# A change to a kernel

A Trainium2 kernel in raw Bass. Each change is traced through the code before it is run; then its result is given, and at the end why.

## The inputs

From the reference program:

~~~python
kernel_name = 'mk_vit_tower_d1_tok_img768_r4_cad461'
~~~

The reference program's inputs, by name, type and shape:

~~~text
x: float32 [64, 3, 96, 96]
L0_tok_ln1_g: float32 [768]
L0_tok_ln1_b: float32 [768]
L0_tok_W_lin: float32 [768, 192]
L0_tok_b_lin: float32 [192]
L0_tok_ln2_g: float32 [192]
L0_tok_ln2_b: float32 [192]
L0_tok_pos_embedding: float32 [1, 37, 192]
L0_tok_cls_token: float32 [1, 1, 192]
L0_attn_Wq: float32 [192, 512]
L0_attn_Wk: float32 [192, 512]
L0_attn_Wv: float32 [192, 768]
L0_attn_Wrk: float32 [32, 512]
L0_attn_r_w_bias: float32 [8, 64]
L0_attn_r_r_bias: float32 [8, 64]
L0_attn_Wo: float32 [768, 192]
L0_attn_bo: float32 [192]
L0_ffn_Wg: float32 [192, 8]
L0_ffn_W1: float32 [8, 192, 768]
L0_ffn_b1: float32 [8, 768]
L0_ffn_W2: float32 [8, 768, 192]
L0_ffn_b2: float32 [8, 192]
~~~

## The kernel

This version passes the check below. Parts that the changes do not touch are left out, as marked.

~~~python
from contextlib import ExitStack
import numpy as np
import concourse.bass as bass
from concourse import mybir
F32 = mybir.dt.float32
BF16 = mybir.dt.bfloat16
F32R = mybir.dt.float32r
I32 = mybir.dt.int32
ALU = mybir.AluOpType
ACT = mybir.ActivationFunctionType
AX = mybir.AxisListType
B, C, IMG, PATCH = 64, 3, 96, 16
NH = IMG // PATCH
D = 192
T = NH * NH + 1
H, K, V, F = 8, 64, 96, 32
R = 2 * T - 1
E, HID = 8, 4 * D
CAP = int(1.25 * B * T * 2 / E)
EPS = 1e-5
IPG = 3
G = IPG * T
NG = -(-B // IPG)
STEPS = NG // 2
ROWS = NG * G
LAST = B * T - (NG - 1) * G
G2 = 2 * G
KD = D // 2
HB = H // 2
WIDE = 640
SKEW = WIDE - 1
REL_IMG = T * SKEW
SPLIT = 96
PD = C * PATCH * PATCH
PC = PD // 128
XF = NH * PD
TAIL = 4
XW = D + TAIL
NT = -(-CAP // 128)
HALF = CAP // 2
HC = HID // 128
NQKV = 2 * H * K + H * V
HIGH_BY_DVE = (1, 3)
N_EARLY, N_CONST, N_QKV, N_AW = 5, 18, 12, 7
UNITS = NH * NH // 2
NF = NH // 2
N_FILL = 2
BY_ACT = ((10, 14), (14, NG))
ND = BY_ACT[0][0]
RANKED = [0, 1, 5, 6, 2, 3, 7, 4, 8, 9, 10]
SLOTS_AFTER = {2: (0,), 4: (1,), 5: (2, 3), 7: (4,), 8: (5,), 9: (6,)}
OWN_BEFORE = {0: (0, 4), 4: (10, 14), 5: (4, 10), 8: (14, NG)}
HALF_ULP = 2.0 ** -25
BIG = 1.0e6
assert NG % 2 == 0 and 36 * WIDE + H * R <= REL_IMG
BLOCKS = ((0, 0), (0, 1), (0, 2), (1, 0), (1, 1))
def head_at(j):
    return j % HB * 2 + j // HB
def is_step(s, n):
    return isinstance(s, int) and s == n
def tile_rows(i):
    return min(128, CAP - 128 * i)
def build(nc, x, ln1_g, ln1_b, W_lin, b_lin, ln2_g, ln2_b, pos_embedding, cls_token,
          Wq, Wk, Wv, Wrk, r_w_bias, r_r_bias, Wo, bo, Wg, W1, b1, W2, b2,
          c_ident, c_block, c_ind, c_pos, c_iota, c_upper, c_real, c_tok, c_blank, out):
    h_dram = nc.dram_tensor("h_tokens", [ROWS, D], F32).ap()
    rel_dram = nc.dram_tensor("rel_scores", [NG * IPG * REL_IMG + WIDE], F32).ap()
    xbuf = nc.dram_tensor("routed_rows", [E * CAP, XW], F32).ap()
    with ExitStack() as ctx:
        def sb(name, shape, dt=F32):
            return ctx.enter_context(nc.sbuf_tensor(name, shape, dt))
        phase = ctx.enter_context(ExitStack())
        def early(name, shape, dt=F32):
            return phase.enter_context(nc.sbuf_tensor(name, shape, dt))
        def sem(name):
            return ctx.enter_context(nc.semaphore(name))
        PS = ctx.enter_context(nc.psum_tensor("PS", [128, 8, 512], F32))
        ident = sb("ident", [128, 128])
        eidx = sb("eidx", [128, E])
        one_row = sb("one_row", [1, 128])
        h_all = sb("h_all", [G, NG + 2, D])
        b1s = sb("b1s", [128, 2, HC])
        b2r = sb("b2r", [1, 2, D])
        first = sb("first", [128, 2, NT])
        wsel = sb("wsel", [128, 2, NT])
        wtmp = sb("wtmp", [128, 2, NT])
        dsti = sb("dsti", [128, 2, NT], I32)
        wh = early("wh", [128, 3, NQKV], F32R)
        wl = early("wl", [128, 2, NQKV], F32R)
        wide = early("wide", [128, (NH // 2) * XF])
        block = early("block", [G, G])
        ind = early("ind", [G, IPG])
        pos_f = early("pos_f", [F, R])
        iota8 = early("iota8", [G, 2, E])
        upper = early("upper", [G, G])
# ... lines 96 to 115 left out
        def carve(memory):
            at = [0]
            def piece(parts, n, dt=F32):
                words = n if dt is F32 else n // 2
                a, at[0] = at[0], at[0] + words
                assert at[0] <= memory.shape[1]
                v = memory[0:parts, a:a + words]
                return v if dt is F32 else v.bitcast(dt)
            return piece
# ... lines 125 to 194 left out
        narrow = narrow_stage.enter_context(nc.sbuf_tensor("narrow", [128, 60 * D], F32))
# ... lines 196 to 206 left out
        before = [piece(G, ROWS, BF16).rearrange("p (i n) -> p i n", i=NG) for _ in range(2)]
        sgn[0] = piece(G, lot_size[0] * ROWS, BF16).rearrange("p (j i n) -> p j i n", j=lot_size[0], i=NG)
        narrow_stage.close()
        woh = early("woh", [128, HC, D], F32R)
        wol = early("wol", [128, HC, D], F32R)
        oTh = early("oTh", [128, 2, HC * G], F32R)
        oTl = early("oTl", [128, 2, HC * G], F32R)
        phase.close()
        w1r = sb("w1r", [128, 3, HID])
        w2r = sb("w2r", [128, HC, D])
        xe = sb("xe", [128, 2, NT, XW])
        w1h = sb("w1h", [128, 3, HID], F32R)
        w1l = sb("w1l", [128, 2, HID], F32R)
        w2hl = sb("w2hl", [128, HC, 2, D], F32R)
        b2hl = sb("b2hl", [1, 2, D], F32R)
        onesr = sb("onesr", [1, 128], F32R)
        xeT = sb("xeT", [128, 3, CAP], F32R)
        hTh = sb("hTh", [128, HC, CAP], F32R)
        hTl = sb("hTl", [128, HC, CAP], F32R)
        hf = sb("hf", [128, 2, CAP])
        ye = sb("ye", [128, 2, NT, D])
        acc = sb("acc", [128, 2, NT, D])
        s_const = sem("const_loaded")
        s_early = sem("tok_weights_loaded")
        s_x = [[sem(f"x_loaded{j}_{f}") for f in range(2)] for j in range(NH // 2)]
        s_aw = sem("attn_weights_loaded")
        s_set = sem("memsets_done")
        s_setv = sem("dve_consts_done")
# ... lines 235 to 306 left out
        s_pb = sem("prio_rows_ready")
        s_bef = sem("before_ready")
        s_cnt = sem("before_counted")
        s_nudge = sem("nudged_prios_ready")
        s_sgn = sem("signs_ready")
        s_own = sem("own_tiles_ready")
        s_pba = sem("prio_rows_ready_act")
        s_xe0 = sem("expert_rows_cleared")
        s_slot = sem("slots_ready")
        s_sct = sem("rows_scattered")
        s_ex = [sem(f"expert_rows_loaded{p}") for p in range(2)]
        s_eb = [sem(f"expert_biases_loaded{p}") for p in range(2)]
        s_w1r = sem("w1_loaded")
        s_w2r = sem("w2_loaded")
        s_w1h = sem("w1_high")
        s_w1l = sem("w1_low")
        s_w2h = sem("w2_high")
        s_w2l = sem("w2_low")
        s_xep = sem("xeT_psum")
        s_xeh = sem("xeT_high")
        s_xel = sem("xeT_low")
        s_hp = sem("hidden_psum")
        s_hg = sem("hidden_ready")
        s_hl = sem("hidden_low_ready")
        s_yp = sem("y_psum")
# ... lines 332 to 337 left out
        s_out = sem("out_started")
        def bc(ap, shape):
            return ap.to_broadcast(shape)
        def heads(bank, n):
            return PS[0:G, bank:bank + 2, :].rearrange("p a (h t) -> p (a h) t", h=HB)[:, :, 0:n]
        def hidden_bank(c):
            return 2 + 2 * (c % 3)
        def both_banks(bank):
            return PS[:, bank:bank + 2, :].rearrange("p a n -> p (a n)")[:, 0:CAP]
        blk = ctx.enter_context(nc.Block())
        @blk.sync
        def _(sp):
            def load_x(j):
                for f in range(2):
                    for u in range(2):
                        sp.dma_start(wide[64 * u:64 * u + 64, j * XF + f * (XF // 2):j * XF + (f + 1) * (XF // 2)],
                                     x[2 * j + u][:, f * (XF // 2):(f + 1) * (XF // 2)]).then_inc(s_x[j][f], 16)
# ... lines 355 to 369 left out
            sp.dma_start(blank[:, :], c_blank).then_inc(s_const, 16)
            sp.dma_start(g2B[:, :], bc(row(ln2_g), [128, D])).then_inc(s_const, 16)
            sp.dma_start(b2B[:, :], bc(row(ln2_b), [128, D])).then_inc(s_const, 16)
            for n in range(NH):
                src = pos_embedding[0, 1 + n * NH:1 + (n + 1) * NH, :].rearrange("(a t) d -> a (t d)", a=1)
                sp.dma_start(posB[64 * (n % 2):64 * (n % 2) + 64, n // 2, :],
                             bc(src, [64, NH * D])).then_inc(s_const, 16)
            sp.dma_start(clsB[:, 0, :], bc(cls_token[0], [64, D])).then_inc(s_const, 16)
            sp.dma_start(clsB[:, 1, :], bc(pos_embedding[0, 0:1, :], [64, D])).then_inc(s_const, 16)
            load_x(2)
            sp.dma_start(wrk[:, :], Wrk).then_inc(s_aw, 16)
            sp.dma_start(rwb[:, :], r_w_bias).then_inc(s_aw, 16)
            sp.dma_start(rrb[:, :], r_r_bias).then_inc(s_aw, 16)
            sp.dma_start(wo[:, :, :], Wo.rearrange("(c p) d -> p c d", p=128)).then_inc(s_aw, 16)
            sp.dma_start(boB[:, :], bc(row(bo), [G, D])).then_inc(s_aw, 16)
            sp.dma_start(wg[:, :, :], Wg.rearrange("(k p) n -> p k n", k=2)).then_inc(s_aw, 16)
            sp.dma_start(tok[:, :], c_tok).then_inc(s_aw, 16)
# ... lines 387 to 389 left out
            sp.dma_start(xbuf[0:n0].rearrange("(p n) w -> p n w", p=128),
                         bc(blank[:, :].rearrange("p (a w) -> p a w", a=1), [128, n0 // 128, XW])).then_inc(s_fill, 16)
            sp.dma_start(xbuf[n0:E * CAP], blank[0:E * CAP - n0, :]).then_inc(s_fill, 16)
            hv = h_dram[0:B * T, :].rearrange("(b t) d -> b t d", t=T)
            for j in range(NH // 2):
# ... lines 395 to 404 left out
                if j == 0:
# ... lines 406 to 411 left out
                    for W in (Wq, Wk, Wv):
                        n = W.shape[1]
                        for p0, b_, r0, rows_ in ((0, 0, 0, 128), (0, 1, 0, 64), (64, 1, 128, 64), (0, 2, 64, 128)):
                            sp.dma_start(wraw[p0:p0 + rows_, b_, at:at + n], W[r0:r0 + rows_]).then_inc(s_qkv, 16)
                        at += n
            for j in range(NH // 2):
# ... lines 418 to 423 left out
            def rows_of(start, n, pitch):
                return rel_dram[bass.ds(start, n * pitch)].rearrange("(p w) -> p w", w=pitch)[:, 0:H * R]
# ... lines 426 to 445 left out
            def load_w1(e):
                w = W1[bass.ds(e, 1)]
                half = w.rearrange("a (c p) n -> p (a c) n", p=64)
                sp.dma_start(w1r[:, 0, :], w.rearrange("a d n -> d (a n)")[0:128]).then_inc(s_w1r, 16)
                sp.dma_start(w1r[0:64, 1, :], half[:, 0, :]).then_inc(s_w1r, 16)
                sp.dma_start(w1r[64:128, 1, :], half[:, 2, :]).then_inc(s_w1r, 16)
                sp.dma_start(w1r[:, 2, :], w.rearrange("a d n -> d (a n)")[64:192]).then_inc(s_w1r, 16)
            def load_w2(e):
                sp.dma_start(w2r[:, :, :], W2[bass.ds(e, 1)].rearrange("a (c p) d -> p (a c) d", p=128)
                             ).then_inc(s_w2r, 16)
            def load_biases(e, p):
                sp.dma_start(b1s[:, p], b1[bass.ds(e, 1)].rearrange("a p c -> p (a c)")).then_inc(s_eb[p], 16)
                sp.dma_start(b2r[:, p], b2[bass.ds(e, 1)]).then_inc(s_eb[p], 16)
            def load_rows(e, p):
                full = CAP // 128
                sp.dma_start(xe[:, p, 0:full],
                             xbuf[bass.ds(e * CAP, full * 128)].rearrange("(n q) w -> q n w", q=128)
                             ).then_inc(s_ex[p], 16)
                sp.dma_start(xe[0:CAP - full * 128, p, full],
                             xbuf[bass.ds(e * CAP + full * 128, CAP - full * 128)]).then_inc(s_ex[p], 16)
            for g in range(2):
                sp.wait_ge(s_h1[g], STEPS)
            og = out[0:(NG - 1) * G].rearrange("(g p) d -> p g d", p=G)
            for p0, p1 in ((0, SPLIT), (SPLIT, G)):
                sp.dma_start(og[p0:p1], h_all[p0:p1, 0:NG - 1]).then_inc(s_out, 16)
# ... lines 471 to 480 left out
            def load_next(e, p, more):
                sp.wait_ge(s_w1h, e)
                sp.wait_ge(s_w1l, e)
                load_w1(e)
                sp.wait_ge(s_w2h, e)
                sp.wait_ge(s_w2l, e)
                load_w2(e)
                if more:
                    sp.wait_ge(s_di, e)
                    sp.wait_ge(s_xep, e)
                    load_rows(e + 1, 1 - p)
                    sp.wait_ge(s_hg, e * HC)
                    sp.wait_ge(s_w2l, e)
                    load_biases(e + 1, 1 - p)
            load_next(1, 1, True)
            with sp.Fori(1, E // 2 - 1) as i:
                load_next(i * 2, 0, True)
                load_next(i * 2 + 1, 1, True)
            load_next(E - 2, 0, True)
            load_next(E - 1, 1, False)
            sp.wait_ge(s_fill, 16 * N_FILL)
            sp.wait_ge(s_ys, 16 * NT * E)
        @blk.tensor
        def _(pe):
            pe.wait_ge(s_early, 16 * N_EARLY)
# ... lines 506 to 511 left out
            def tok_transpose(u):
                j, w = units[u]
                if w % (NH // 2) == 0:
                    pe.wait_ge(s_x[j][w // (NH // 2)], 32)
                if u >= 2:
                    pe.wait_ge(s_tTa, u - 1)
                for c in range(PC):
                    last = pe.transpose(PS[:, 2 * (u % 2) + c // 3, 128 * (c % 3):128 * (c % 3) + 128],
                                        xv[:, j, w, 128 * c:128 * c + 128], ident[:, :])
                last.then_inc(s_tT, 1)
            def tok_product(u):
                pe.wait_ge(s_tTa, u + 1)
                if u == 3:
                    pe.wait_ge(s_cb, 1)
                if u >= 4:
                    pe.wait_ge(s_tze, u - 3)
                for c in range(PC):
                    last = pe.matmul(PS[:, 4 + u % 4, 0:D], xTt[:, u % 2, c, :], W_cen[:, c, :],
                                     start=(c == 0), stop=(c == PC - 1))
                last.then_inc(s_tz, 1)
            tok_transpose(0)
            for c in range(PC):
                pe.matmul(PS[:, 7, 0:D], bc(bb1[:, c:c + 1], [128, 128]), W_raw[:, c, :], start=(c == 0), stop=False)
            pe.matmul(PS[:, 7, 0:D], ones[0:1, :], blin[:, :], start=False, stop=True).then_inc(s_brow, 1)
            pe.wait_ge(s_wc, 1)
            for u in range(len(units)):
# ... lines 538 to 547 left out
            def rows_transposed(s):
                pe.wait_ge(s_xn, s + 1)
                if not is_step(s, 0):
                    pe.wait_ge(s_v[1], s)
                for g in range(2):
                    for k in range(2):
                        last = pe.transpose(PS[:, 2, k * G2 + g * G:k * G2 + (g + 1) * G],
                                            xn[:, g, k * 64:k * 64 + 128], ident[0:G, 0:G])
                last.then_inc(s_xTp, 1)
            def project(m2, w0, bank, done):
                for m in (2 * m2, 2 * m2 + 1):
                    for nth, (w, b_) in enumerate(BLOCKS):
                        lhsT = (wh, wl)[w][:, b_, w0 + m * 128:w0 + (m + 1) * 128]
                        last = pe.matmul(PS[:, bank, (m % 2) * G2:(m % 2 + 1) * G2], lhsT, xT[:, b_, :],
                                         start=(nth == 0 and m % 2 == 0), stop=(nth == len(BLOCKS) - 1),
                                         skip_group_check=True)
                last.then_inc(done, 1)
            def relative(g):
                for h in range(H):
                    q0 = 64 * (h % 2)
                    last = pe.matmul(PS[0:G, (6, 0)[g] + h % 2, (h // 2) * R:(h // 2 + 1) * R],
                                     qr[q0:q0 + 64, h // 2, g * G:(g + 1) * G], rk[q0:q0 + 64, h // 2, :],
                                     start=(h // 2 == 0), stop=True, skip_group_check=True)
                last.then_inc(s_rp[g], 1)
            def probs_transposed(g):
                for j in range(H):
                    last = pe.transpose(heads(4 - 2 * g, G)[:, j, :], pb[:, g, j * G:(j + 1) * G], ident[0:G, 0:G])
                last.then_inc(s_ptp[g], 1)
            def probs_values(g):
                for j in range(H):
                    h = head_at(j)
                    last = pe.matmul(heads(4 - 2 * g, V)[:, j, :],
                                     pT[:, g, j * G:(j + 1) * G], v_sb[:, g, h * V:(h + 1) * V],
                                     start=(j % HB == 0), stop=True, skip_group_check=True)
                last.then_inc(s_op[g], 1)
            def outputs_transposed(g):
                for c in range(HC):
                    last = pe.transpose(PS[:, (6, 4)[g] + c // 3, (c % 3) * G:(c % 3 + 1) * G],
                                        o_sb[:, g, c * 128:(c + 1) * 128], ident[0:G, 0:G])
                last.then_inc(s_otp[g], 1)
            def output_product(g):
                for c in range(HC):
                    at = slice(c * G, (c + 1) * G)
                    pe.matmul(PS[0:G, g, 0:D], oTh[:, g, at], woh[:, c, :], start=(c == 0), stop=False)
                    pe.matmul(PS[0:G, g, 0:D], oTh[:, g, at], wol[:, c, :], start=False, stop=False)
                    last = pe.matmul(PS[0:G, g, 0:D], oTl[:, g, at], woh[:, c, :], start=False, stop=(c == HC - 1))
                last.then_inc(s_wop[g], 1)
            def values(g):
                for n in range(2):
                    at = 2 * H * K + n * HB * V
                    for nth, (w, b_) in enumerate(BLOCKS):
                        last = pe.matmul(PS[0:G, 2 * g + n, 0:HB * V], xT[:, b_, g * G:(g + 1) * G],
                                         (wh, wl)[w][:, b_, at:at + HB * V],
                                         start=(nth == 0), stop=(nth == len(BLOCKS) - 1))
                last.then_inc(s_vp[g], 1)
            def content(g):
                for h in range(H):
                    q0 = 64 * (h % 2)
                    last = pe.matmul(heads(4 + 2 * g, G)[:, h % 2 * HB + h // 2, :],
                                     qw[q0:q0 + 64, h // 2, g * G:(g + 1) * G],
                                     kT[q0:q0 + 64, h // 2, g * G:(g + 1) * G],
                                     start=(h // 2 == 0), stop=True, skip_group_check=True)
                last.then_inc(s_sp[g], 1)
            def gate_rows(s):
                for g in range(2):
                    pe.wait_ge(s_xr[g], s + 1)
                    for k in range(2):
                        last = pe.transpose(PS[0:KD, 3, k * G2 + g * G:k * G2 + (g + 1) * G],
                                            xn2[:, g, k * KD:(k + 1) * KD], ident[0:G, 0:G])
                last.then_inc(s_xrp, 1)
            def gate(s):
                pe.wait_ge(s_xrT, s + 1)
                for g in range(2):
                    for k in range(2):
                        last = pe.matmul(PS[0:G, 3, g * E:(g + 1) * E], xnT[:, k, g * G:(g + 1) * G], wg[:, k, :],
                                         start=(g == 0 and k == 0), stop=(k == 1), skip_group_check=True)
                last.then_inc(s_lp, 1)
# ... lines 625 to 729 left out
            for nth, j in enumerate(2 * q + a for q in RANKED for a in range(2)):
# ... lines 731 to 734 left out
                else:
                    pe.wait_ge(s_sgn, lot[0] + 1)
                pe.wait_ge(s_own, [a <= j < b_ for a, b_ in OWN_BEFORE.values()].index(True) + 1)
                if nth % 2 == 0 and nth >= 4:
                    pe.wait_ge(s_slot, nth // 2 - 1)
# ... lines 740 to 751 left out
            def expert_rows(e, p, i2, e_before=None):
                pe.wait_ge(s_ex[p], i2 * 32 + 32)
                for k in range(2):
                    if k == 1 and e_before is not None:
                        pe.wait_ge(s_hg, e_before * HC + 4)
                    for i in range(NT):
                        n = tile_rows(i)
                        last = pe.transpose(PS[:, 2 * k + i // 4, 128 * (i % 4):128 * (i % 4) + n],
                                            xe[0:n, p, i, k * 64:k * 64 + 128], ident[0:n, 0:n])
                last.then_inc(s_xep, 1)
            def hidden(e, first):
                pe.wait_ge(s_xeh, e + 1)
                pe.wait_ge(s_xel, e + 1)
                pe.wait_ge(s_w1h, e + 1)
                pe.wait_ge(s_w1l, e + 1)
                if first:
                    pe.wait_ge(s_zw, 1)
                for c in range(HC):
                    if c == 1 and not first:
                        pe.wait_ge(s_ye, e * NT)
                    if c >= 3:
                        pe.wait_ge(s_hg, e * HC + c - 2)
                    w = slice(c * 128, (c + 1) * 128)
                    for n in range(2):
                        for nth, (hl, b_) in enumerate(BLOCKS):
                            last = pe.matmul(PS[:, hidden_bank(c) + n, 0:HALF], (w1h, w1l)[hl][:, b_, w],
                                             xeT[:, b_, n * HALF:(n + 1) * HALF],
                                             start=(nth == 0), stop=(nth == len(BLOCKS) - 1))
                    last.then_inc(s_hp, 1)
            def results(e):
                pe.wait_ge(s_w2h, e + 1)
                pe.wait_ge(s_w2l, e + 1)
                pe.wait_ge(s_hg, e * HC + HC - 1)
                pe.wait_ge(s_hl, e * HC + HC - 1)
                for i in range(NT):
                    bank = 4 + i % 4
                    n = tile_rows(i)
                    if i >= 4:
                        pe.wait_ge(s_ye, e * NT + i - 3)
                    both = lambda w: w.rearrange("p a d -> p (a d)")
                    pe.matmul(PS[0:n, bank, 0:2 * D], onesr[:, 0:n], both(b2hl[:, :, :]), start=True, stop=False)
                    at = slice(128 * i, 128 * i + n)
                    for c in range(HC):
                        if i == 0 and c == HC - 1:
                            pe.wait_ge(s_hg, e * HC + HC)
                            pe.wait_ge(s_hl, e * HC + HC)
                        pe.matmul(PS[0:n, bank, 0:D], hTl[:, c, at], w2hl[:, c, 0, :], start=False, stop=False,
                                  skip_group_check=True)
                        last = pe.matmul(PS[0:n, bank, 0:2 * D], hTh[:, c, at], both(w2hl[:, c, :, :]),
                                         start=False, stop=(c == HC - 1))
                    last.then_inc(s_yp, 1)
            expert_rows(0, 0, 0)
            hidden(0, True)
            expert_rows(1, 1, 0, 0)
            results(0)
            with pe.Fori(0, E // 2 - 1) as i:
                hidden(i * 2 + 1, False)
                expert_rows(i * 2 + 2, 0, i + 1, i * 2 + 1)
                results(i * 2 + 1)
                hidden(i * 2 + 2, False)
                expert_rows(i * 2 + 3, 1, i + 1, i * 2 + 2)
                results(i * 2 + 2)
# ... lines 814 to 816 left out
        def _(act):
# ... lines 818 to 823 left out
            def rows_transposed(s):
                act.wait_ge(s_xTp, s + 1)
                nc.scalar.copy(xT[:, 0:2, :].rearrange("p k n -> p (k n)"), PS[:, 2, 0:2 * G2]).then_inc(s_xTh, 1)
            def queries(s, q, bias, done):
                for m in range(HB):
                    if m % 2 == 0:
                        act.wait_ge(s_qp, s * 2 + m // 2 + 1)
                    last = nc.scalar.activation(q[:, m, :], PS[:, 1 - m // 2, (m % 2) * G2:(m % 2 + 1) * G2],
                                                ACT.Identity, bias=bias[:, m:m + 1], scale=K ** -0.5)
                last.then_inc(done, 1)
            def relative(s, g):
                act.wait_ge(s_rp[g], s + 1)
                if not is_step(s, 0):
                    act.wait_ge(s_ro[g], 96 * s)
                nc.scalar.copy(rel[:, g, :].rearrange("p (a n) -> p a n", a=2),
                               PS[0:G, (6, 0)[g]:(8, 2)[g], 0:HB * R]).then_inc(s_re[g], 1)
            def outputs(s, g):
                act.wait_ge(s_otp[g], s + 1)
                nc.scalar.copy(oTh[:, g, :].rearrange("p (a n) -> p a n", a=2),
                               PS[:, (6, 4)[g]:(8, 6)[g], 0:3 * G]).then_inc(s_oth[g], 1)
            def values(s, g):
                act.wait_ge(s_vp[g], s + 1)
                nc.scalar.copy(v_sb[:, g, :].rearrange("p (a n) -> p a n", a=2),
                               PS[0:G, 2 * g:2 * g + 2, 0:HB * V]).then_inc(s_v[g], 1)
            def probs(s, g):
                act.wait_ge(s_sh[g], s + 1)
                nc.scalar.activation(
                    pb[:, g, :].rearrange("p (h i t) -> p h i t", h=H, i=IPG),
                    bc(sc[:, g, :].rearrange("p (h a t) -> p h a t", h=H, a=1), [G, H, IPG, T]),
                    ACT.Exp).then_inc(s_p[g], 1)
            def gate_rows(s):
                act.wait_ge(s_xrp, s + 1)
                nc.scalar.copy(xnT[:, :, :].rearrange("p k n -> p (k n)"), PS[0:KD, 3, 0:2 * G2]).then_inc(s_xrT, 1)
            def logits(s):
                act.wait_ge(s_lp, s + 1)
                nc.scalar.copy(logit[:, bass.ds(2 * s, 2), :],
                               PS[0:G, 3, 0:2 * E].rearrange("p (g e) -> p g e", g=2)).then_inc(s_l, 1)
            act.wait_ge(s_qkv, 16 * N_QKV)
            nc.scalar.copy(wh[:, :, :], wraw[:, :, :]).then_inc(s_wh, 1)
            act.wait_ge(s_aw, 16 * N_AW)
            nc.scalar.copy(woh[:, :, :], wo[:, :, :]).then_inc(s_woh, 1)
            rows_transposed(0)
            def step(s):
# ... lines 867 to 913 left out
            def w1_high(e):
                act.wait_ge(s_w1r, e * 64 + 64)
                if not is_step(e, 0):
                    act.wait_ge(s_hp, e * HC)
                nc.scalar.copy(w1h[:, :, :], w1r[:, :, :]).then_inc(s_w1h, 1)
            def rows_high(e):
                act.wait_ge(s_xep, e + 1)
                for k in range(2):
                    last = nc.scalar.copy(xeT[:, k, :], both_banks(2 * k))
                last.then_inc(s_xeh, 1)
            def expert(e, p, i2, first):
                act.wait_ge(s_w2r, e * 16 + 16)
                if not first:
                    act.wait_ge(s_yp, e * NT)
                act.wait_ge(s_eb[p], i2 * 32 + 32)
                nc.scalar.copy(b2hl[:, 0, :], b2r[:, p, :])
                nc.scalar.copy(w2hl[:, :, 0, :], w2r[:, :, :]).then_inc(s_w2h, 1)
                for c in range(HC):
                    act.wait_ge(s_hp, e * HC + c + 1)
                    src = PS[:, hidden_bank(c):hidden_bank(c) + 2, 0:HALF]
                    if not first or c >= 2:
                        act.wait_ge(s_hl, e * HC + c - 1)
                    last = nc.scalar.activation(hf[:, c % 2, :].rearrange("p (a n) -> p a n", a=2), src, ACT.Gelu,
                                                bias=b1s[:, p, c:c + 1])
                    if c not in HIGH_BY_DVE:
                        last = nc.scalar.activation(hTh[:, c, :].rearrange("p (a n) -> p a n", a=2), src, ACT.Gelu,
                                                    bias=b1s[:, p, c:c + 1])
                    last.then_inc(s_hg, 1)
# ... lines 942 to 952 left out
                    w1_high(e + 1)
            expert(E - 1, 1, E // 2 - 1, False)
        @blk.vector
        def _(dve):
            v = nc.vector
            def ch(ins):
                dve.drain()
            v.memset(ones[:, :], 1.0)
            v.memset(zeros[:, :], 0.0).then_inc(s_set, 1)
            v.memset(meanw[:, :], 1.0 / PD).then_inc(s_set, 1)
            v.memset(h_all[:, NG:NG + 2, :], 0.0)
            v.memset(onesb[:, :], 1.0)
            v.memset(one_row[:, :], 1.0)
            v.memset(nhalf[:, :], -0.5).then_inc(s_setv, 1)
            v.memset(wl[0:64, 1, :].bitcast(F32), 0.0)
            dve.wait_ge(s_early, 16 * N_EARLY)
            for c in range(PC):
                last = v.tensor_scalar(W_cen[:, c, :], W_raw[:, c, :], g1[:, c:c + 1], None, ALU.mult)
            last.then_inc(s_gw, 1)
            dve.wait_ge(s_gw, 1)
            def ln1_stats(j, w):
                if w % (NH // 2) == 0:
                    dve.wait_ge(s_x[j][w // (NH // 2)], 32)
                for q in range(2):
                    v.bn_stats(bn1[:, j, w, q, :], xv[:, j, w, q * (PD // 2):(q + 1) * (PD // 2)])
            def ln1_end(j):
                dve.drain()
                for w in range(NH):
                    last = v.bn_aggr(mv1[:, j, w, :], bn1[:, j, w, :, :])
                ch(last)
                v.tensor_scalar(ve1[:, j, :], mv1[:, j, :, 1], EPS, None, ALU.add).then_inc(s_v1, 1)
            dve.wait_ge(s_mean, 1)
            for c in range(PC):
# ... lines 986 to 993 left out
            def ln2_stats(j, f):
                ws = range(f * NF, (f + 1) * NF)
                dve.wait_ge(s_tze, j * NH + (f + 1) * NF)
                for w in ws:
                    last = v.bn_stats(bnt[:, j, w, :], zt[:, j, w, :])
                ch(last)
                for w in ws:
                    last = v.bn_aggr(mvt[:, j, w, :], bnt[:, j, w, :])
                ch(last)
                v.tensor_scalar(vet[:, j, f * NF:(f + 1) * NF], mvt[:, j, f * NF:(f + 1) * NF, 1], EPS, None, ALU.add
                                ).then_inc(s_v2, 1)
            def ln2_rows(j, f):
                dve.wait_ge(s_r2, 2 * j + f + 1)
                for w in range(f * NF, (f + 1) * NF):
                    last = v.tensor_scalar(zt[:, j, w, :], zt[:, j, w, :], mvt[:, j, w, 0:1], rst[:, j, w:w + 1],
                                           ALU.subtract, ALU.mult)
                last.then_inc(s_tn, 1)
            for j in range(NH // 2):
                dve.wait_ge(s_r1, j + 1)
                for w in range(NH):
                    u = j * NH + w
                    dve.wait_ge(s_tz, u + 1)
                    v.scalar_tensor_tensor(zt[:, j, w, :], PS[:, 4 + u % 4, 0:D], rs1[:, j, w:w + 1], cB[:, :],
                                           ALU.mult, ALU.add).then_inc(s_tze, 1)
                    if j + 1 < NH // 2:
                        ln1_stats(j + 1, w)
# ... lines 1020 to 1031 left out
            v.tensor_tensor(z3, z3, posB[:, NH // 2 - 1, NF * D:].rearrange("p (w d) -> p w d", w=NF),
                            ALU.add).then_inc(s_ht_last, 1)
            dve.wait_ge(s_const, 16 * N_CONST)
            dve.wait_ge(s_wh, 1)
            v.tensor_tensor(wl[:, 0, :], wraw[:, 0, :], wh[:, 0, :].bitcast(F32), ALU.subtract)
            v.tensor_tensor(wl[64:128, 1, :], wraw[64:128, 2, :], wh[64:128, 2, :].bitcast(F32),
                            ALU.subtract).then_inc(s_wl, 1)
            dve.wait_ge(s_rkp, 1)
            v.tensor_copy(rk[:, :, :].rearrange("p m r -> p (m r)"), PS[:, 6, 0:HB * R]).then_inc(s_rk, 1)
            def ln1_var(s):
                for g in range(2):
                    ch(v.bn_stats(st[:, :], h_all[:, 2 * s + g, :]))
                    ch(v.bn_aggr(mv[:, g, :], st[:, :]))
                v.tensor_scalar(ve[:, :], mv[:, :, 1], EPS, None, ALU.add).then_inc(s_va, 1)
            def ln1_rows(s):
                dve.wait_ge(s_ra, s + 1)
                for g in range(2):
                    last = v.tensor_scalar(xn[:, g, :], h_all[:, 2 * s + g, :], mv[:, g, 0:1], rs[:, g:g + 1],
                                           ALU.subtract, ALU.mult)
                last.then_inc(s_xn, 1)
            def rows_low(s):
                dve.wait_ge(s_xTh, s + 1)
                ch(v.tensor_tensor(xT[:, 2, :], PS[:, 2, G2:2 * G2], xT[:, 1, :].bitcast(F32), ALU.subtract))
                v.tensor_tensor(xT[0:64, 1, :], PS[0:64, 2, 0:G2], xT[0:64, 0, :].bitcast(F32),
                                ALU.subtract).then_inc(s_xT, 1)
            def keys(s):
                for m2 in range(2):
                    dve.wait_ge(s_kp, s * 2 + m2 + 1)
                    v.tensor_copy(kT[:, 2 * m2:2 * m2 + 2, :].rearrange("p m n -> p (m n)"),
                                  PS[:, 2 + m2, 0:2 * G2]).then_inc(s_k, 1)
            def softmax(s):
                for g in range(2):
# ... lines 1064 to 1075 left out
                    v.tensor_tensor(a3, a3, bc(mx[:, g, :].rearrange("p (h a) -> p h a", a=1), [G, H, T]),
                                    ALU.subtract).then_inc(s_sh[g], 1)
            def masked(s):
                for g in range(2):
# ... lines 1080 to 1092 left out
            def outputs_low(s, g):
                dve.wait_ge(s_oth[g], s + 1)
                part = lambda t: t[:, g, :].rearrange("p (a n) -> p a n", a=2)
                v.tensor_tensor(part(oTl), PS[:, (6, 4)[g]:(8, 6)[g], 0:3 * G], part(oTh).bitcast(F32),
                                ALU.subtract).then_inc(s_ot[g], 1)
# ... lines 1098 to 1153 left out
            def lowest(src, m):
                ch(v.tensor_tensor(tmp8[:, :, :], src, col(m[:, :]), ALU.is_equal))
                ch(v.scalar_tensor_tensor(tmp8[:, :, :], tmp8[:, :, :], -8.0, io8, ALU.mult, ALU.add))
            def one_hot(k, ii):
                ch(v.tensor_reduce(ii[:, :], tmp8[:, :, :], AX.X, ALU.min))
                ch(v.tensor_tensor(oh[:, k], io, col(ii[:, :]), ALU.is_equal))
# ... lines 1160 to 1163 left out
            ch(v.tensor_reduce(m2[:, :], l2[:, :, :], AX.X, ALU.max))
            v.tensor_tensor(ex[:, :], m2[:, :], m1[:, :], ALU.subtract).then_inc(s_d, 1)
            lowest(l2[:, :, :], m2)
            dve.wait_ge(s_e, 1)
            ch(v.tensor_scalar(w01[:, 0, :], ex[:, :], 1.0, None, ALU.add))
            ch(v.reciprocal(w01[:, 0, :], w01[:, 0, :]))
            v.tensor_scalar(prio[:, :], w01[:, 0, :], -0.75, -0.25, ALU.add, ALU.max).then_inc(s_prio, 1)
            v.tensor_tensor(w01[:, 1, :], w01[:, 0, :], ex[:, :], ALU.mult)
            one_hot(1, i2)
# ... lines 1173 to 1177 left out
            v.tensor_scalar(prio_up[:, :], prio[:, :], HALF_ULP, None, ALU.add)
            v.tensor_scalar(prio_dn[:, :], prio[:, :], -HALF_ULP, None, ALU.add).then_inc(s_nudge, 1)
            v.tensor_scalar(lower_by[:, :], upper[:, :], HALF_ULP, None, ALU.mult)
            def prio_rows(b_):
                dve.wait_ge(s_pbp, b_ + 1)
                v.tensor_copy(prow[:, b_ * 4 * G:(b_ + 1) * 4 * G], PS[0:G, b_, 0:4 * G]).then_inc(s_pb, 1)
                dve.wait_ge(s_pb, b_ + 1)
            def rows_carry():
                v.tensor_copy(xr_all[:, :, D], w01[:, 0, :])
                v.tensor_copy(xr_all[:, :, D + 1], w01[:, 1, :])
                v.tensor_copy(xr_all[:, :, D + 2], i1[:, :])
                v.tensor_copy(xr_all[:, :, D + 3], tok[:, :])
                for k, ii in enumerate((i1, i2)):
                    v.tensor_scalar(base[:, k, :], ii[:, :], float(CAP), BIG, ALU.mult, ALU.add)
                v.tensor_scalar(ohh[:, :, :], ohb[:, :, :], 0.5, None, ALU.mult)
                v.tensor_scalar(ohn[:, :, :], ohb[:, :, :], -0.5, None, ALU.mult)
                ch(v.tensor_reduce(ohs[:, :], ohb[:, :, :].rearrange("p g e -> p e g"), AX.X, ALU.add))
                v.tensor_scalar(ohsb[:, :], ohs[:, :], 0.5, None, ALU.mult)
            def compare(j):
                pj = prow[:, j * G:(j + 1) * G]
                if j >= 2:
                    dve.wait_ge(s_cnt, 2 * RANKED.index(j // 2 - 1) + j % 2 + 1)
                for a, b_, op in ((0, j, ALU.is_le), (j + 1, NG, ALU.is_lt)):
                    if b_ > a:
                        last = v.tensor_tensor(before[j % 2][:, a:b_, :],
                                               bc(pj.rearrange("p (a n) -> p a n", a=1), [G, b_ - a, G]),
                                               bc(prio[:, a:b_].rearrange("p (i a) -> p i a", a=1),
                                                  [G, b_ - a, G]), op)
                last.then_inc(s_bef, 1)
            def compare_own(a, b_):
                tiles = [G, b_ - a, G]
                if b_ > 8:
                    dve.wait_ge(s_pba, 1)
                p3 = prow[:, a * G:b_ * G].rearrange("p (j n) -> p j n", j=b_ - a)
                l3 = bc(lower_by[:, :].rearrange("p (a n) -> p a n", a=1), tiles)
                ch(v.tensor_tensor(nudged[:, a:b_, :], p3, l3, ALU.subtract))
                v.tensor_tensor(own[:, a:b_, :], nudged[:, a:b_, :],
                                bc(prio[:, a:b_].rearrange("p (j a) -> p j a", a=1), tiles),
                                ALU.is_lt).then_inc(s_own, 1)
            def slots(nth):
# ... lines 1218 to 1227 left out
                v.scalar_tensor_tensor(sloti[:, :, w2], keep[:, :, w2], -BIG, slot[:, :, w2], ALU.mult,
                                       ALU.add).then_inc(s_slot, 1)
            prio_rows(0)
            for j in range(ND):
# ... lines 1232 to 1242 left out
            def w1_low(e):
                dve.wait_ge(s_w1h, e + 1)
                v.tensor_tensor(w1l[:, 0, :], w1r[:, 0, :], w1h[:, 0, :].bitcast(F32), ALU.subtract)
                v.tensor_tensor(w1l[64:128, 1, :], w1r[64:128, 2, :], w1h[64:128, 2, :].bitcast(F32),
                                ALU.subtract).then_inc(s_w1l, 1)
            def rows_low(e, p):
                dve.wait_ge(s_xeh, e + 1)
                ch(v.tensor_tensor(xeT[:, 2, :], both_banks(2), xeT[:, 1, :].bitcast(F32), ALU.subtract))
                v.tensor_tensor(xeT[0:64, 1, :], both_banks(0)[0:64], xeT[0:64, 0, :].bitcast(F32),
                                ALU.subtract).then_inc(s_xel, 1)
            def routing(e, p, i):
                t = lambda n: xe[:, p, :, D + n]
                ch(v.tensor_scalar(first[:, p, :], t(2), eidx[:, bass.ds(e, 1)], None, ALU.is_equal))
                ch(v.tensor_tensor(wtmp[:, p, :], first[:, p, :], t(0), ALU.mult))
                ch(v.tensor_scalar(first[:, p, :], first[:, p, :], -1.0, 1.0, ALU.mult, ALU.add))
                ch(v.tensor_tensor(wsel[:, p, :], first[:, p, :], t(1), ALU.mult))
                v.tensor_tensor(wsel[:, p, :], wsel[:, p, :], wtmp[:, p, :], ALU.add).then_inc(s_wsel, 1)
                if not is_step(i, 0):
                    dve.wait_ge(s_ys, (i * 2 + p - 1) * (16 * NT))
                v.tensor_copy(dsti[:, p, :], t(3)).then_inc(s_di, 1)
            def hidden_low(e, p):
                dve.wait_ge(s_w2h, e + 1)
                v.tensor_tensor(b2hl[:, 1, :], b2r[:, p, :], b2hl[:, 0, :].bitcast(F32), ALU.subtract)
                v.tensor_tensor(w2hl[:, :, 1, :], w2r[:, :, :], w2hl[:, :, 0, :].bitcast(F32), ALU.subtract
                                ).then_inc(s_w2l, 1)
                for c in range(HC):
                    dve.wait_ge(s_hg, e * HC + c + 1)
                    if c in HIGH_BY_DVE:
                        ch(v.tensor_copy(hTh[:, c, :], hf[:, c % 2, :]))
                    v.tensor_tensor(hTl[:, c, :], hf[:, c % 2, :], hTh[:, c, :].bitcast(F32), ALU.subtract
                                    ).then_inc(s_hl, 1)
            def results(e, p, i, more):
                dve.wait_ge(s_acc, e * (16 * NT) + 16 * NT)
                for n in range(NT):
                    if more and n == 2:
                        w1_low(e + 1)
                    dve.wait_ge(s_yp, e * NT + n + 1)
                    r = tile_rows(n)
                    last = v.scalar_tensor_tensor(acc[0:r, p, n, :], PS[0:r, 4 + n % 4, D:2 * D],
                                                  wsel[0:r, p, n:n + 1], acc[0:r, p, n, :], ALU.mult, ALU.add)
                    if n in (0, 2):
                        continue
                    ch(last)
                    for m in (n - 1, n) if n in (1, 3) else (n,):
                        r = tile_rows(m)
                        v.scalar_tensor_tensor(ye[0:r, p, m, :], PS[0:r, 4 + m % 4, 0:D], wsel[0:r, p, m:m + 1],
                                               acc[0:r, p, m, :], ALU.mult, ALU.add).then_inc(s_ye, 1)
            v.memset(w1l[0:64, 1, :].bitcast(F32), 0.0).then_inc(s_zw, 1)
            v.tensor_copy(onesr[:, :], one_row[:, :])
            w1_low(0)
            rows_low(0, 0)
            routing(0, 0, 0)
            hidden_low(0, 0)
            rows_low(1, 1)
            results(0, 0, 0, True)
            routing(1, 1, 0)
            with dve.Fori(0, E // 2 - 1) as i:
                for p in (1, 0):
                    e = i * 2 + 2 - p
                    hidden_low(e, p)
                    rows_low(e + 1, 1 - p)
# ... lines 1304 to 1308 left out
        def _(pool):
            p_ = nc.gpsimd
            def rsqrt(o, i):
                return p_.tensor_tensor(o, i, nhalf[0:i.shape[0], 0:i.shape[1]], ALU.pow)
            pool.wait_ge(s_setv, 1)
            def rstd1(j):
                pool.wait_ge(s_v1, j + 1)
                rsqrt(rs1[:, j, :], ve1[:, j, :]).then_inc(s_r1, 1)
            def rstd2(j, f):
                pool.wait_ge(s_v2, 2 * j + f + 1)
                rsqrt(rst[:, j, f * NF:(f + 1) * NF], vet[:, j, f * NF:(f + 1) * NF]).then_inc(s_r2, 1)
            def rows(b_, n):
                return bc(b_[:, :].rearrange("p (a d) -> p a d", a=1), [128, n, D])
            def positions(j):
                pv = posB[:, j, :].rearrange("p (w d) -> p w d", w=NH)
                p_.tensor_tensor(pv, pv, rows(b2B, NH), ALU.add).then_inc(s_pos, 1)
            def finish(j, f):
                pool.wait_ge(s_tn, 2 * j + f + 1)
                pool.wait_ge(s_pos, j + 1)
                zh = zt[:, j, f * NF:(f + 1) * NF]
                p_.tensor_tensor(zh, zh, rows(g2B, NF), ALU.mult)
                pool.drain()
                p_.tensor_tensor(zh, zh, posB[:, j, f * NF * D:(f + 1) * NF * D].rearrange("p (w d) -> p w d", w=NF),
                                 ALU.add).then_inc(s_ht, 1)
            rstd1(0)
            rstd2(0, 0)
            rstd1(1)
            rstd2(0, 1)
            pool.wait_ge(s_const, 16 * N_CONST)
            p_.tensor_tensor(clsP[:, :], clsB[:, 0, :], clsB[:, 1, :], ALU.add).then_inc(s_cls, 1)
            positions(0)
            finish(0, 0)
# ... lines 1341 to 1352 left out
            def ln1(s):
                pool.wait_ge(s_va, s + 1)
                rsqrt(rs[:, :], ve[:, :]).then_inc(s_ra, 1)
            def bias(s):
                pool.wait_ge(s_xn, s + 1)
                hs = h_all[:, bass.ds(2 * s, 2), :]
                p_.tensor_tensor(hs, hs, bc(boB[:, :].rearrange("p (a d) -> p a d", a=1), [G, 2, D]),
                                 ALU.add).then_inc(s_hb, 1)
            def ln2(s):
                for g in range(2):
                    pool.wait_ge(s_vb[g], s + 1)
                    rsqrt(rs2[:, g:g + 1], ve2[:, g:g + 1]).then_inc(s_rb[g], 1)
                for g in range(2):
                    pool.wait_ge(s_xr[g], s + 1)
                    p_.tensor_copy(xr_all[:, 2 * s + g, 0:D], xn2[:, g, :]).then_inc(s_xrc[g], 1)
# ... lines 1368 to 1380 left out
            for nth, g in enumerate(2 * q + a for q in RANKED for a in range(2)):
                if nth % 2 == 0:
                    pool.wait_ge(s_slot, nth // 2 + 1)
                for k in range(2):
                    p_.indirect_dma_start(xbuf, bass.IndirectOffsetOnAxis(ap=sloti[:, k, g:g + 1], axis=0),
                                          xr_all[:, g, :], None, bounds_check=E * CAP - 1,
                                          oob_is_err=False).then_inc(s_sct, 16)
            pool.wait_ge(s_sct, 16 * 2 * NG)
            p_.memset(acc[:, :, :, :], 0.0).then_inc(s_acc0, 1)
            pool.wait_ge(s_acc0, 1)
            def expert(e, p):
# ... lines 1392 to 1394 left out
                else:
                    pool.wait_ge(s_ys, 16 * NT * e)
                for n in range(NT):
                    r = tile_rows(n)
                    p_.indirect_dma_start(acc[0:r, p, n, :], None, out,
                                          bass.IndirectOffsetOnAxis(ap=dsti[0:r, p, n:n + 1], axis=0),
                                          bounds_check=B * T - 1, oob_is_err=False).then_inc(s_acc, 16)
                for n in range(NT):
                    r = tile_rows(n)
                    pool.wait_ge(s_ye, e * NT + n + 1)
                    p_.indirect_dma_start(out, bass.IndirectOffsetOnAxis(ap=dsti[0:r, p, n:n + 1], axis=0),
                                          ye[0:r, p, n, :], None, bounds_check=B * T - 1,
# ... lines 1407 to 1409 left out
_INS = ["x", "L0_tok_ln1_g", "L0_tok_ln1_b", "L0_tok_W_lin", "L0_tok_b_lin", "L0_tok_ln2_g", "L0_tok_ln2_b",
# ... lines 1411 to 1433 left out
def kernel(**inputs):
# ... lines 1435 to 1439 left out
    for name, a in feed:
# ... lines 1441 to 1452 left out
        args.append(nc.dram_tensor(name, a.shape, mybir.dt.from_np(a.dtype), kind="ExternalInput").ap())
    args.append(nc.dram_tensor("out", (B * T, D), F32, kind="ExternalOutput").ap())
# ... lines 1455 to 1458 left out
~~~

## The check

Each version is built for the chip and then run in the instruction-level simulator with its race detector on. The run must end, and the outputs must be finite and agree with the reference within bounds. A version can fail by a data race, a semaphore race, a deadlock, NaN or inf, wrong values, a read of memory that it has not written, or a refusal by the build. The simulator fills memory that was never written with NaN and refuses most reads of bytes that still belong to an earlier tile. The race detector takes semaphore waits and drains, with what follows from them, as order. Queue order serves between TensorE's matmuls and transposes, except in the row-tile case below; on another engine it does not order a compute instruction's write after an earlier compute instruction's read, whatever the distance. It also counts as data races, when nothing orders them, two engines on one PSUM bank and 32-partition quadrant, reads included; two matmuls from different row tiles of one tiling mode into one bank and quadrant; and two Pool instructions in which different Q7 cores both read or both write the same 16 partitions, the cores being counted from each operand's start partition. A wait on an engine's compute instruction covers its earlier compute instructions. Most reads of SBUF or PSUM bytes last written under another tensor's name are refused, padding included.

## Change 1, to the kernel above

~~~diff
--- before.py
+++ after.py
@@ -77,10 +77,9 @@
         PS = ctx.enter_context(nc.psum_tensor("PS", [128, 8, 512], F32))
         ident = sb("ident", [128, 128])
         eidx = sb("eidx", [128, E])
-        one_row = sb("one_row", [1, 128])
         h_all = sb("h_all", [G, NG + 2, D])
         b1s = sb("b1s", [128, 2, HC])
-        b2r = sb("b2r", [1, 2, D])
+        b2r = sb("b2r", [128, 2, D])
         first = sb("first", [128, 2, NT])
         wsel = sb("wsel", [128, 2, NT])
         wtmp = sb("wtmp", [128, 2, NT])
@@ -218,8 +217,6 @@
         w1h = sb("w1h", [128, 3, HID], F32R)
         w1l = sb("w1l", [128, 2, HID], F32R)
         w2hl = sb("w2hl", [128, HC, 2, D], F32R)
-        b2hl = sb("b2hl", [1, 2, D], F32R)
-        onesr = sb("onesr", [1, 128], F32R)
         xeT = sb("xeT", [128, 3, CAP], F32R)
         hTh = sb("hTh", [128, HC, CAP], F32R)
         hTl = sb("hTl", [128, HC, CAP], F32R)
@@ -455,7 +452,7 @@
                              ).then_inc(s_w2r, 16)
             def load_biases(e, p):
                 sp.dma_start(b1s[:, p], b1[bass.ds(e, 1)].rearrange("a p c -> p (a c)")).then_inc(s_eb[p], 16)
-                sp.dma_start(b2r[:, p], b2[bass.ds(e, 1)]).then_inc(s_eb[p], 16)
+                sp.dma_start(b2r[:, p], bc(b2[bass.ds(e, 1)], [128, D])).then_inc(s_eb[p], 16)
             def load_rows(e, p):
                 full = CAP // 128
                 sp.dma_start(xe[:, p, 0:full],
@@ -789,16 +786,15 @@
                     if i >= 4:
                         pe.wait_ge(s_ye, e * NT + i - 3)
                     both = lambda w: w.rearrange("p a d -> p (a d)")
-                    pe.matmul(PS[0:n, bank, 0:2 * D], onesr[:, 0:n], both(b2hl[:, :, :]), start=True, stop=False)
                     at = slice(128 * i, 128 * i + n)
                     for c in range(HC):
                         if i == 0 and c == HC - 1:
                             pe.wait_ge(s_hg, e * HC + HC)
                             pe.wait_ge(s_hl, e * HC + HC)
-                        pe.matmul(PS[0:n, bank, 0:D], hTl[:, c, at], w2hl[:, c, 0, :], start=False, stop=False,
-                                  skip_group_check=True)
-                        last = pe.matmul(PS[0:n, bank, 0:2 * D], hTh[:, c, at], both(w2hl[:, c, :, :]),
-                                         start=False, stop=(c == HC - 1))
+                        pe.matmul(PS[0:n, bank, 0:2 * D], hTh[:, c, at], both(w2hl[:, c, :, :]),
+                                  start=(c == 0), stop=False, skip_group_check=True)
+                        last = pe.matmul(PS[0:n, bank, 0:D], hTl[:, c, at], w2hl[:, c, 0, :], start=False,
+                                         stop=(c == HC - 1), skip_group_check=True)
                     last.then_inc(s_yp, 1)
             expert_rows(0, 0, 0)
             hidden(0, True)
@@ -926,7 +922,6 @@
                 if not first:
                     act.wait_ge(s_yp, e * NT)
                 act.wait_ge(s_eb[p], i2 * 32 + 32)
-                nc.scalar.copy(b2hl[:, 0, :], b2r[:, p, :])
                 nc.scalar.copy(w2hl[:, :, 0, :], w2r[:, :, :]).then_inc(s_w2h, 1)
                 for c in range(HC):
                     act.wait_ge(s_hp, e * HC + c + 1)
@@ -962,7 +957,6 @@
             v.memset(meanw[:, :], 1.0 / PD).then_inc(s_set, 1)
             v.memset(h_all[:, NG:NG + 2, :], 0.0)
             v.memset(onesb[:, :], 1.0)
-            v.memset(one_row[:, :], 1.0)
             v.memset(nhalf[:, :], -0.5).then_inc(s_setv, 1)
             v.memset(wl[0:64, 1, :].bitcast(F32), 0.0)
             dve.wait_ge(s_early, 16 * N_EARLY)
@@ -1262,7 +1256,6 @@
                 v.tensor_copy(dsti[:, p, :], t(3)).then_inc(s_di, 1)
             def hidden_low(e, p):
                 dve.wait_ge(s_w2h, e + 1)
-                v.tensor_tensor(b2hl[:, 1, :], b2r[:, p, :], b2hl[:, 0, :].bitcast(F32), ALU.subtract)
                 v.tensor_tensor(w2hl[:, :, 1, :], w2r[:, :, :], w2hl[:, :, 0, :].bitcast(F32), ALU.subtract
                                 ).then_inc(s_w2l, 1)
                 for c in range(HC):
@@ -1273,6 +1266,12 @@
                                     ).then_inc(s_hl, 1)
             def results(e, p, i, more):
                 dve.wait_ge(s_acc, e * (16 * NT) + 16 * NT)
+                dve.wait_ge(s_eb[p], i * 32 + 32)
+                for n in range(NT):
+                    r = tile_rows(n)
+                    v.scalar_tensor_tensor(acc[0:r, p, n, :], b2r[0:r, p, :], wsel[0:r, p, n:n + 1],
+                                           acc[0:r, p, n, :], ALU.mult, ALU.add)
+                dve.drain()
                 for n in range(NT):
                     if more and n == 2:
                         w1_low(e + 1)
@@ -1288,7 +1287,6 @@
                         v.scalar_tensor_tensor(ye[0:r, p, m, :], PS[0:r, 4 + m % 4, 0:D], wsel[0:r, p, m:m + 1],
                                                acc[0:r, p, m, :], ALU.mult, ALU.add).then_inc(s_ye, 1)
             v.memset(w1l[0:64, 1, :].bitcast(F32), 0.0).then_inc(s_zw, 1)
-            v.tensor_copy(onesr[:, :], one_row[:, :])
             w1_low(0)
             rows_low(0, 0)
             routing(0, 0, 0)
~~~

### Trace

1. Hunks in diff order.
 - Allocation: `one_row` goes; `b2r` becomes `[128, 2, D]`. `b2hl` and `onesr` go.
 - SP `load_biases`: the `b2r[:, p]` load becomes a 128-partition broadcast, still +16 on `s_eb[p]`.
 - PE `results`: the bias matmul goes. The hTh product over columns 0:384 now comes first and carries `start`; the hTl product over 0:192 follows and carries the last `stop`. Banks are 4 + i % 4.
 - ACT `expert`: the `b2hl[:, 0]` copy goes; its `s_eb[p]` wait stays.
 - DVE: the `one_row` memset, the `b2hl[:, 1]` subtract and the `onesr` copy go. `results` gains a wait on `s_eb[p]`, NT in-place updates `acc += b2r * wsel`, and a drain.

2. Constants. CAP = int(1.25·64·37·2/8) = 740, NT = 6 with a last tile of 100 rows, HC = 6, D = 192, E = 8.

3. Space and names. `b2r` kept 2·192·4 = 1536 bytes on each partition even with one row, since the allocator reserves the bytes on all partitions. The three removed tensors free space, so nothing grows. The new DMA writes all 128 partitions of `b2r[:, p]`, covering the read `b2r[0:r, p, :]` for r = 128 or 100. `one_row`, `onesr` and `b2hl` have no remaining reader in the printed lines.

4. The DMA form. `b2[bass.ds(e, 1)]` is [1, D], broadcast to [128, D]. The file already loads `bc(row(bo), [G, D])` in the same style. A DMA source may repeat, as the Trainium skill's DMA page states; the destination names each byte once. Both sides are F32, so no cast is asked of the SP queue. The count per expert remains 32.

5. PE accumulation. Is anything added onto stale data? At c = 0 the hTh matmul with `start=True` clears the bank's bits for its quadrants and writes columns 0:384. The hTl matmul at c = 0 finds bits set on 0:192 and adds. Every later c adds in the same way. The columns 0:192 gather hTh·w2h + hTl·w2h and the columns 192:384 gather hTh·w2l, as before without the bias. The columns 192:384 see no `stop=True`, but the Trainium skill's PSUM page says `last_mm` has no observable effect on the chip, and both calls carry `skip_group_check=True`. What the builder makes of the missing stop there is not shown. The start matmul of tile i ≥ 4 still follows `pe.wait_ge(s_ye, e * NT + i - 3)`, which precedes it in the loop. Arithmetic closes too: the old bias reached the output multiplied by `wsel`, and so does the new.

6. Removed ACT and DVE work. The `b2hl` copy was followed by `w2hl[:, :, 0, :]` carrying `s_w2h`; that increment stays. `s_w2l` stays on the w2hl subtract. No semaphore count changes.

7. The new DVE updates. Are `acc` and `wsel` ready? `dve.wait_ge(s_acc, e * 96 + 96)` precedes them and covers the six gathers. `wsel` is written by `routing(0, 0, 0)`, and `hidden_low(0, 0)` runs `ch`, which drains, at c = 1 and c = 3 before `results(0, ...)`. The six updates touch disjoint n; each is in place. The added `dve.drain()` stands before the loop that reads `acc` again. Operands are SBUF, all starting at partition 0. These points hold.

8. Arrival of `b2r` for expert 0. `results` waits for `s_eb[0] >= 32`. The two loads of the first pair give 32, and the next pair on parity 0 is issued only after `s_hg >= 6`, which ACT reaches after its own `s_eb[0] >= 32` wait. So 32 means the first pair only, and the wait is sound. The `i` handed over inside the Fori is left out.

9. The other direction: when may SP overwrite `b2r[:, 0]`? `load_next(1, 1, True)` ends with `load_biases(2, 0)`. The waits in front of it on SP are:
 - `s_w1h >= 1`, `s_w1l >= 1`: `w1_high(0)`, `w1_low(0)`.
 - `s_w2h >= 1`, `s_w2l >= 1`: the w2 split in `expert(0)` and in `hidden_low(0, 0)`.
 - `s_di >= 1`: `routing(0, 0, 0)`.
 - `s_xep >= 1`: `expert_rows(0)`.
 - `s_hg >= 6`: the six Gelu steps of expert 0 on ACT.

10. DVE order for expert 0: `w1_low(0)`, `rows_low(0, 0)`, `routing(0, 0, 0)`, `hidden_low(0, 0)`, `rows_low(1, 1)`, `results(0, 0, 0, True)`. The last reads `b2r[0:r, 0, :]`. The latest DVE increment SP waits for is `s_w2l` = 1, raised near the start of `hidden_low(0, 0)`, before all hTl work and before `results`. A wait on an engine's compute instruction covers its earlier compute instructions, not later ones.

11. Could an indirect path reach `results(0)`? Its completion shows in `s_ye`, in `s_w1l` = 2 from `w1_low(1)` at n = 2, and in what follows. PE `hidden(1, False)` waits `s_ye >= 6` only at c = 1, after which `s_hp` and then `s_hg` of expert 1 rise; that is `s_hg` of 7 and up, and SP asked for 6. `s_w1l >= 2` is asked by `load_next(2, ...)`, which SP reaches after `load_biases(2, 0)`. Nothing orders the DVE read before the DMA write of `b2r[:, 0]`. The old readers were the ACT copy, ahead of `s_w2h`, and the DVE subtract, ahead of `s_w2l`; the SP waits matched those and not the moved read.

12. A middle trip. `load_next(4, 0, True)` issues `load_biases(5, 1)` after `s_hg >= 24`, `s_w2l >= 4`, `s_w1l >= 4`. The last is `w1_low(3)` inside `results(2)`. The previous reader of parity 1 is `results(3)`, whose six bias updates follow `hidden_low(3)`. `s_hg >= 24` reaches back through `hidden(3)` to `s_ye >= 18`, which is `results(2)`. Again one expert short. The last biases load, expert 7 in `load_next(6, 0, True)`, repeats it against `results(5)`.

13. Is the order hit in practice as well? In `results(0)` the reads also wait for `s_acc >= 96`, the Pool gathers, and for `rows_low(1, 1)`. The SP load needs only the end of expert 0's Gelu. A 128-partition DMA can land before or while the reads run, which would give expert 2's bias to expert 0; the detector needs no such timing, as the pair is unordered.

14. Weighing. Space, DMA form, PSUM flags, and semaphore counts hold on the printed lines. The unordered pair, DVE reading `b2r[:, p]` in `results(e)` and SP loading it for expert e + 2, exists from expert 0 on every schedule, before any output comparison. Wrong values would be only a consequence. The forecast is a data race on `b2r`.

Verdict before the run: it fails with a data race (chance of passing: 4 in 100).

### Result

The version failed with a data race.

~~~text
RaceCondition: Single-core race (core 0)
READ(b2r) without proper synchronization with prior op WRITE(b2r) that updates expert_biases_loaded0 to 64, but this READ only waited on expert_biases_loaded0 >= 32. The prior op is SDMA packets on HWDGE queue of SP (qSPDynamicHW) engines 0,1,2,3,4,5,6,7,8,9,10,11,12,13,14,15 (#275 on engine 0).
Prior Instruction I-300 :  SP DMACopy out=[dt.float32@b2r_set:[[384, 128], [1, 192]]] in=[dt.float32@L0_ffn_b2_set+384:[[0, 128], [1, 192]]] queue=qSPDynamicHW mode=Copy oob_is_err=True cce_op=AluOpType.bypass single_packet=False ant_dge_precooked=True  update:S[expert_biases_loaded0]+=16
Current Instruction I-3955 : DVE TensorScalarPtr wait:S[expert_biases_loaded0]>=32 out=[dt.float32@acc_set:[[2304, 128], [1, 192]]] in=[dt.float32@b2r_set:[[384, 128], [1, 192]], dt.float32@wsel_set:[[12, 128], [1, 1]], dt.float32@acc_set:[[2304, 128], [1, 192]]] op0=AluOpType.mult reverse0=False op1=AluOpType.add reverse1=False apply_transpose=False is_tensor_scalar_addr=False is_scalar_tensor_tensor=True is_tensor_tensor_scan=False negate_second_output=False 
~~~

## Trying a fix

Step 9, with steps 10 and 11, found it: I-300 is `load_biases(2, 0)`, source offset 384 = 2 * 192, lifting `expert_biases_loaded0` to 64; I-3955, whose wait is 32, fits expert 0's bias update in `results`. SP needs a DVE count raised after that read: `s_ye`.

~~~diff
--- before.py
+++ after.py
@@ -489,4 +489,5 @@
                     sp.wait_ge(s_hg, e * HC)
                     sp.wait_ge(s_w2l, e)
+                    sp.wait_ge(s_ye, e * NT - NT + 1)
                     load_biases(e + 1, 1 - p)
             load_next(1, 1, True)
~~~

The first `s_ye` increment of expert e - 1 follows its six bias reads and the drain, so SP reloads that parity only afterwards; for e = 1 the count is 1. Weights and rows needed to reach it are issued earlier, so no printed cycle appears. Remaining risks are the left-out pair index given to `results`, where an index one too high would now deadlock, and the missing stop on columns 192:384. Both look smaller than the closed fault. Chance of passing: 85 in 100.

The patched version passed the check.

The pass confirms that `sp.wait_ge(s_ye, e * NT - NT + 1)` orders the refill after the reads; it was not run on a chip. The patch cures the fault and keeps the whole change. It asks slightly more than needed, since expert e - 1's first `s_ye` increment also waits for two PE results. The forecast's doubt over the pair index rested on left-out lines; the pass rules out the feared deadlock.

## Why change 1 failed

The deciding rule is the check's, that between engines only semaphore waits and drains, with what follows from them, count as order; the Trainium skill's architecture page calls unsynced concurrent access to the same memory a real hazard. Before the change the readers were the ACT copy ahead of `s_w2h` and the subtract ahead of `s_w2l`, so the same SP waits covered them. A chip could give expert 0 expert 2's bias (not run).

The trace in hindsight. Steps 9 and 10 decided it: they listed what SP waits for and set it against the vector engine's order.

Step 11 has one false number: "that is `s_hg` of 7 and up". `hidden(1, False)` waits for `s_ye` only at c = 1, and c = 0 of expert 1 already gives `s_hg` 7. The values behind that wait begin at 8. SP asks for 6, so the finding stands. The step also takes `s_w1l` = 2 as showing that `results(0)` is complete. `w1_low(1)` runs inside it at n = 2, so that count shows its bias reads done but not its end.

Step 8's first pair of loads rests on left-out lines, and so does the `i` passed inside the `Fori`. The result supports the first pair: expert 2's load reaches 64.

Step 5's doubt about the missing `stop` on columns 192:384 is settled for build and simulator: the patched version passed without touching it. No second fault was named.

To carry over. When a change moves or adds a reader of a buffer that is refilled, check that the refill's waits, directly or through other engines' waits, follow the completion of the new read, not only of the old one.
